# A change to a kernel

A Trainium2 kernel in Tile for eight cores. Each change is traced through the code before it is run; then its result is given, and at the end why.

## The reference

~~~python
import numpy as np
import jax
import jax.numpy as jnp
def _softmax(x, axis=-1):
    return jax.nn.softmax(x, axis=axis)
def _gelu(x):
    return jax.nn.gelu(x, approximate=True)
def _silu(x):
    return jax.nn.silu(x)
def _sigmoid(x):
    return jax.nn.sigmoid(x)
def _layernorm(x, axis=-1, eps=1e-05):
    m = jnp.mean(x, axis=axis, keepdims=True)
    v = jnp.var(x, axis=axis, keepdims=True)
    return (x - m) / jnp.sqrt(v + eps)
def _scatter_add(tgt, idx, src, axis=0):
    return tgt.at[idx].add(src)
def _segment_sum(src, seg, n):
    return jax.ops.segment_sum(src, seg, n)
kernel_name = 'mk_seq_preln_d1_jaxref_r8_60cff7'
def setup_float32(seed: int=0):
    np.random.seed(seed)
    _w = jnp.asarray
    def _L0_attn_setup():
        import jax, jax.numpy as jnp
        import numpy as np
        D_MODEL, D_STATE, BATCH, SEQ_LEN = (128, 64, 4, 512)
        key = jax.random.key(0)
        k1, k2, k3, k4 = jax.random.split(key, 4)
        x = jax.random.normal(k1, (BATCH, SEQ_LEN, D_MODEL), dtype=jnp.float32)
        A = jax.random.normal(k2, (D_STATE, D_STATE), dtype=jnp.float32) * 0.01
        B = jax.random.normal(k3, (D_STATE, D_MODEL), dtype=jnp.float32) * 0.01
        C = jax.random.normal(k4, (D_MODEL, D_STATE), dtype=jnp.float32) * 0.01
        D = jnp.ones((D_MODEL,), dtype=jnp.float32)
        return {'x': x, 'A': A, 'B': B, 'C': C, 'D': D}
    _L0_attn_in = _L0_attn_setup()
    def _L0_ffn_setup():
        import jax, jax.numpy as jnp
        import numpy as np
        B, S, H, F, E = (1, 256, 128, 256, 8)
        def _swiglu(x, wg, wu, wd):
            return jax.nn.silu(x @ wg.T) * (x @ wu.T) @ wd.T
        key = jax.random.key(0)
        ks = jax.random.split(key, 8)
        sc = 1.0 / np.sqrt(H)
        scf = 1.0 / np.sqrt(F)
        return {'hidden_states': jax.random.normal(ks[0], (B, S, H), jnp.float32), 'gate_w': jax.random.normal(ks[1], (E, H), jnp.float32) * sc, 'shared_gate': jax.random.normal(ks[2], (F, H), jnp.float32) * sc, 'shared_up': jax.random.normal(ks[3], (F, H), jnp.float32) * sc, 'shared_down': jax.random.normal(ks[4], (H, F), jnp.float32) * scf, 'r_gate': jax.random.normal(ks[5], (E, F, H), jnp.float32) * sc, 'r_up': jax.random.normal(ks[6], (E, F, H), jnp.float32) * sc, 'r_down': jax.random.normal(ks[7], (E, H, F), jnp.float32) * scf}
    _L0_ffn_in = _L0_ffn_setup()
    _d = {'L0_attn_x': _L0_attn_in['x'], 'L0_attn_A': _L0_attn_in['A'], 'L0_attn_B': _L0_attn_in['B'], 'L0_attn_C': _L0_attn_in['C'], 'L0_attn_D': _L0_attn_in['D'], 'L0_ffn_gate_w': _L0_ffn_in['gate_w'], 'L0_ffn_shared_gate': _L0_ffn_in['shared_gate'], 'L0_ffn_shared_up': _L0_ffn_in['shared_up'], 'L0_ffn_shared_down': _L0_ffn_in['shared_down'], 'L0_ffn_r_gate': _L0_ffn_in['r_gate'], 'L0_ffn_r_up': _L0_ffn_in['r_up'], 'L0_ffn_r_down': _L0_ffn_in['r_down']}
    _x0 = _d['L0_attn_x']
    _d['L0_attn_x'] = jax.random.normal(jax.random.fold_in(jax.random.key(0), 1), (16, 512, 128), dtype=_x0.dtype)
    del _x0
    return _d
def reference_float32(L0_attn_x, L0_attn_A, L0_attn_B, L0_attn_C, L0_attn_D, L0_ffn_gate_w, L0_ffn_shared_gate, L0_ffn_shared_up, L0_ffn_shared_down, L0_ffn_r_gate, L0_ffn_r_up, L0_ffn_r_down):
    def _L0_attn_ref(x, A, B, C, D):
        import jax, jax.numpy as jnp
        import numpy as np
        D_MODEL, D_STATE, BATCH, SEQ_LEN = (128, 64, 4, 512)
        a = jnp.diagonal(A)
        Bu = jnp.einsum('sd,bld->lbs', B, x)
        def step(h, bu_t):
            h = a * h + bu_t
            return (h, h)
        h0 = jnp.zeros((x.shape[0], a.shape[0]), dtype=x.dtype)
        _, hs = jax.lax.scan(step, h0, Bu)
        y = jnp.einsum('ds,lbs->bld', C, hs) + D * x
        return y
    def _L0_ffn_ref(hidden_states, gate_w, shared_gate, shared_up, shared_down, r_gate, r_up, r_down):
        import jax, jax.numpy as jnp
        import numpy as np
        B, S, H, F, E = (1, 256, 128, 256, 8)
        def _swiglu(x, wg, wu, wd):
            return jax.nn.silu(x @ wg.T) * (x @ wu.T) @ wd.T
        b, s, h = hidden_states.shape
        x = hidden_states.reshape(-1, h)
        shared_out = _swiglu(x, shared_gate, shared_up, shared_down)
        logits = x @ gate_w.T
        top_id = jnp.argmax(logits, axis=-1)
        score = jax.nn.sigmoid(jnp.max(logits, axis=-1))
        xs = x * score[:, None]
        def body(acc, ws):
            wg, wu, wd, e = ws
            xe = jnp.where((top_id == e)[:, None], xs, 0.0)
            return (acc + _swiglu(xe, wg, wu, wd), None)
        acc0 = jnp.zeros_like(x)
        routed_out, _ = jax.lax.scan(body, acc0, (r_gate, r_up, r_down, jnp.arange(E)))
        return (shared_out + routed_out).reshape(b, s, h)
    x = L0_attn_x
    x = x + _L0_attn_ref(_layernorm(x, axis=-1), L0_attn_A, L0_attn_B, L0_attn_C, L0_attn_D)
    x = x + _L0_ffn_ref(_layernorm(x, axis=-1), L0_ffn_gate_w, L0_ffn_shared_gate, L0_ffn_shared_up, L0_ffn_shared_down, L0_ffn_r_gate, L0_ffn_r_up, L0_ffn_r_down)
    return x
_drawn_inputs = setup_float32
def setup_float32(seed=0):
    import zlib
    import numpy as np
    out = dict(_drawn_inputs(seed))
    spreads = {'L0_attn_D': (1.0, 0.2)}
    factors = {'L0_attn_A': 35.827, 'L0_attn_B': 4.788, 'L0_attn_C': 4.686}
    for name, (base, spread) in spreads.items():
        noise = np.random.default_rng([zlib.crc32(name.encode()), seed]).standard_normal(out[name].shape)
        drawn = base * np.exp(spread * noise) if base else spread * noise
        out[name] = jnp.asarray(drawn.astype(out[name].dtype))
    for name, factor in factors.items():
        out[name] = (out[name] * factor).astype(out[name].dtype)
    return out
def setup_inputs():
    return {k: jnp.asarray(v).astype(jnp.bfloat16) for k, v in setup_float32(0).items()}
def reference(**inputs):
    out = reference_float32(**{k: v.astype(jnp.float32) for k, v in inputs.items()})
    return jax.tree.map(lambda v: v.astype(jnp.bfloat16), out)
~~~

## The kernel

This version passes the check below.

~~~python
from concourse import bass, mybir
from concourse.libnrt import (
    PhysicalAddress,
    get_dma_mask_from_physical,
    logical_to_physical_core_id,
)
BF = mybir.dt.bfloat16
F16 = mybir.dt.float16
F32 = mybir.dt.float32
I32 = mybir.dt.int32
AF = mybir.ActivationFunctionType
OP = mybir.AluOpType
AX = mybir.AxisListType
ET = mybir.EngineType
NE = 8
CAP = 64
CORES = 8
SHIFT = 319
BIG = 2048
def input_shard_spec():
    eight = ("core_a", "core_b", "hbm")
    four = ("core_b", "hbm")
    return {"L0_attn_x": (eight, None, None)} | {
        n: (four, None, None) for n in ("L0_ffn_r_gate", "L0_ffn_r_up", "L0_ffn_r_down")}
def phys_of(lg, node):
    return logical_to_physical_core_id(lg % 128, node, trn_type="TRN2")
def die_of(arm):
    rank = arm.logical % CORES
    base = arm.logical - rank
    first = rank - rank % 4
    return rank, base, first, [phys_of(base + first + i, arm.node_id_4) for i in range(4)]
def sent_by(arm):
    return sum(bin(get_dma_mask_from_physical(arm.pa.phys, to)).count("1") for to in die_of(arm)[3])
def kernel(tc, ins, outs):
    nc = tc.nc
    V, S, G, T, Y = nc.vector, nc.scalar, nc.gpsimd, nc.tensor, nc.sync
    x_in = ins["L0_attn_x"]
    out = outs[0]
    todo = []
    def at(t, fn, *a):
        todo.append((t, len(todo), fn, a))
    with (
        tc.sbuf_pool(name="sb", bufs=1) as sb,
        tc.tile_pool(name="psc", bufs=2, space=bass.MemoryType.PSUM) as psc,
        tc.tile_pool(name="psf", bufs=4, space=bass.MemoryType.PSUM) as psf,
        tc.tile_pool(name="psx", bufs=1, space=bass.MemoryType.PSUM) as psx,
        tc.sbuf_pool(name="rot", bufs=3) as rot,
    ):
        def st(name, shape, dt=BF):
            return sb.tile(shape, dt, name=name, tag=name)
        cnt = [0]
        def ps(pool, dt=F32):
            cnt[0] += 1
            t = pool.tile([128, 512], F32, name=f"ps{cnt[0]}", tag="t")
            return t[:] if dt == F32 else t[:].bitcast(dt)
        x_sb = st("x_sb", [128, 2, 2, 2, 128])
        for k, q in ((0, Y), (1, S)):
            q.dma_start(
                out=x_sb[:, k].rearrange("p s j d -> p s (j d)"),
                in_=x_in[:, k * 256:(k + 1) * 256, :].rearrange("s (p j) d -> p s (j d)", j=2),
            )
        own = st("own", [128, 2, 3, 256])
        for i, nm in enumerate(("L0_ffn_r_gate", "L0_ffn_r_up")):
            Y.dma_start(out=own[:, :, i], in_=ins[nm][:, :, :].rearrange("e (p j) h -> p e (j h)", j=2))
        Y.dma_start(out=own[:, :, 2], in_=ins["L0_ffn_r_down"][:, :, :].rearrange("e h f -> h e f"))
        Bn = st("Bn", [64, 128])
        Y.dma_start(out=Bn[:], in_=ins["L0_attn_B"][:, :])
        A = ins["L0_attn_A"]
        acol = st("acol", [128, 1])
        Y.dma_start(out=acol[:], in_=bass.AP(getattr(A, "tensor", A), 0, [[0, 2], [65, 64], [1, 1]]))
        C = ins["L0_attn_C"]
        Cn = st("Cn", [128, 128])
        Y.dma_start(out=Cn[:].rearrange("p (i c) -> p i c", i=2), in_=bass.AP(getattr(C, "tensor", C), 0, [[64, 128], [0, 2], [1, 64]]))
        Dcol = st("Dcol", [128, 1])
        Y.dma_start(out=Dcol[:], in_=ins["L0_attn_D"][:].rearrange("(p o) -> p o", o=1))
        gwn = st("gwn", [8, 128])
        Y.dma_start(out=gwn[:], in_=ins["L0_ffn_gate_w"][:, :])
        shr = st("shr", [128, 3, 256])
        for i, nm in enumerate(("L0_ffn_shared_gate", "L0_ffn_shared_up")):
            Y.dma_start(out=shr[:, i], in_=ins[nm][:, :].rearrange("(p j) h -> p (j h)", j=2))
        Y.dma_start(out=shr[:, 2], in_=ins["L0_ffn_shared_down"][:, :])
        epst = st("epst", [128, 1], F32)
        G.memset(epst[:], 1e-5)
        mhalf = st("mhalf", [128, 4], F32)
        G.memset(mhalf[:], -0.5)
        ones = st("ones", [128, 128])
        G.memset(ones[:], 1.0)
        onesh = st("onesh", [128, 128], F16)
        G.memset(onesh[:], 1.0)
        warm = st("warm", [128, 1], F32)
        S.activation(warm[:], epst[:], AF.Sqrt, bias=epst[:], scale=1.0)
        identb = st("identb", [128, 128], BF)
        G.affine_select(identb[:], ones[:], [[-1, 128]], OP.is_equal, 0.0, base=0, channel_multiplier=1)
        identh = st("identh", [128, 128], F16)
        G.affine_select(identh[:], onesh[:], [[-1, 128]], OP.is_equal, 0.0, base=0, channel_multiplier=1)
        us = st("us", [128, 128])
        G.affine_select(us[:], ones[:], [[1, 128]], OP.is_gt, 0.0, base=0, channel_multiplier=-1)
        w1 = st("w1", [128, 128])
        G.affine_select(w1[:], us[:], [[-1, 128]], OP.not_equal, -float(BIG), base=0, channel_multiplier=1)
        npi = st("npi", [128, 1], I32)
        G.iota(npi[:], [[0, 1]], base=SHIFT, channel_multiplier=-1)
        npm = st("npm", [128, 1], F32)
        eoff = st("eoff", [128, 4, 8])
        iota2 = st("iota2", [128, 8, CAP], F16)
        srow2 = st("srow2", [128, 2, 512], F16)
        iota = st("iota", [128, 8, CAP], F16)
        ei = st("ei", [128, 4, 8], I32)
        ioi = st("ioi", [128, 8, CAP], I32)
        def consts_late():
            G.iota(ei[:], [[0, 4], [256, 8]], base=40, channel_multiplier=0)
            G.tensor_copy(eoff[:], ei[:])
            G.iota(ioi[:], [[256, 8], [1, CAP]], base=-BIG, channel_multiplier=0)
            G.tensor_copy(iota[:], ioi[:])
            G.tensor_copy(npm[:], npi[:])
            G.tensor_scalar(npm[64:128], npm[64:128], float(CAP - 256), None, OP.add)
        class LN:
            def __init__(self, nm, src, dst):
                self.src, self.dst = src, dst
                self.stt = st(nm + "st", [128, 4, 6], F32)
                self.mv = st(nm + "mv", [128, 4, 2], F32)
                self.std = st(nm + "std", [128, 4], F32)
                self.rstd = st(nm + "rstd", [128, 4], F32)
                self.nb = st(nm + "nb", [128, 4], F32)
            def stats(self, *js):
                for j in js:
                    V.bn_stats(self.stt[:, j], self.src(j))
            def aggr(self):
                for j in range(4):
                    V.bn_aggr(self.mv[:, j], self.stt[:, j])
            def sqrt(self):
                S.activation(self.std[:], self.mv[:, :, 1], AF.Sqrt, bias=epst[:], scale=1.0)
            def recip(self, nb=True):
                V.reciprocal(self.rstd[:], self.std[:])
                if nb:
                    V.scalar_tensor_tensor(self.nb[:], self.mv[:, :, 0], -1.0, self.rstd[:], OP.mult, OP.mult)
            def rsqrt_pool(self):
                G.tensor_scalar(self.std[:], self.mv[:, :, 1], 1e-5, None, OP.add)
                G.tensor_tensor(self.rstd[:], self.std[:], mhalf[:], OP.pow)
            def nbias_pool(self):
                G.tensor_tensor(self.nb[:], self.mv[:, :, 0], self.rstd[:], OP.mult)
                G.tensor_scalar(self.nb[:], self.nb[:], -1.0, None, OP.mult)
            def nbias(self):
                V.scalar_tensor_tensor(self.nb[:], self.mv[:, :, 0], -1.0, self.rstd[:], OP.mult, OP.mult)
            def apply(self, j, e):
                if e is S:
                    S.activation(self.dst(j), self.src(j), AF.Identity, bias=self.nb[:, j:j + 1], scale=self.rstd[:, j:j + 1])
                else:
                    e.tensor_scalar(self.dst(j), self.src(j), self.mv[:, j, 0:1], self.rstd[:, j:j + 1], OP.subtract, OP.mult)
        xn = st("xn", [128, 2, 4, 128])
        xnT = st("xnT", [128, 2, 2, 256])
        hT = st("hT", [128, 512])
        smallT = st("smallT", [128, 200])
        diagD = st("diagD", [128, 128])
        BT, CT, gwT = smallT[:, 0:64], smallT[:, 64:192], smallT[:, 192:200]
        X1 = [psx.tile([128, 512], F32, name=f"X1{s}", tag=f"X1{s}") for s in range(2)]
        x2n = st("x2n", [128, 2, 4, 128])
        x2nT = st("x2nT", [128, 2, 512])
        mine = [st(f"mine{i}", [128, 768]) for i in range(2)]
        Wsh = st("Wsh", [128, 768])
        Wall = [st(f"Wall{i}", [128, 4, 768]) for i in range(2)]
        def wgu(e, i, b):
            o = i * 256 + b * 128
            return Wsh[:, o:o + 128] if e == 8 else Wall[e % 2][:, e // 2, o:o + 128]
        def wdn(e, b):
            o = 512 + b * 128
            return Wsh[:, o:o + 128] if e == 8 else Wall[e % 2][:, e // 2, o:o + 128]
        Dc32 = st("Dc32", [128, 1], F32)
        def x1blk(k, m):
            c = (k * 2 + m % 2) * 128
            return X1[m // 2][:, c:c + 128]
        def small_b():
            tp = ps(psf, BF)
            T.transpose(tp[:, 0:64], Bn[:], identb[0:64, 0:64])
            S.copy(BT, tp[:, 0:64])
        def small_d():
            V.tensor_copy(Dc32[:], Dcol[:])
            V.tensor_scalar(diagD[:], identb[:], Dc32[:, 0:1], None, OP.mult)
        def small_c():
            tp = ps(psf, BF)
            T.transpose(tp[:, 0:128], Cn[:], identb[:])
            T.transpose(tp[:, 128:136], gwn[:], identb[0:8, 0:8])
            S.copy(smallT[:, 64:200], tp[:, 0:136])
        def x1_init(s):
            T.matmul(X1[s][:], identb[:], x_sb[:, :, s].rearrange("p k j d -> p k (j d)"), start=True, stop=False,
                     skip_group_check=True)
        def xn_T(k):
            tp = ps(psc, BF)
            for m in range(4):
                T.transpose(tp[:, m * 128:(m + 1) * 128], xn[:, k, m], identb[:])
            S.copy(xnT[:, k].rearrange("d s (p j) -> d s j p", j=2), tp[:, 0:512].rearrange("d (s j p) -> d s j p", s=2, j=2))
        bus = {}
        def bu(k):
            b = bus[k] = ps(psf if k else psc)
            for s in range(2):
                T.matmul(b[64 * s:64 * s + 64, 0:256], BT, xnT[:, k, s], start=True, stop=True)
        def scan(k, lo=0, hi=256):
            c = k * 256 + lo
            V.tensor_tensor_scan(hT[:, c:k * 256 + hi], acol[:, 0:1].to_broadcast([128, hi - lo]), bus[k][:, lo:hi],
                                 0.0 if c == 0 else hT[:, c - 1:c], OP.mult, OP.add)
        def dmm(k):
            for m in range(4):
                T.matmul(x1blk(k, m), xnT[:, k, m // 2].rearrange("d (p j) -> d j p", j=2)[:, m % 2], diagD[:],
                         start=False, stop=False, skip_group_check=True)
        def cmm(k):
            for j in range(2):
                for s in range(2):
                    hv = hT[64 * s:64 * s + 64, k * 256:(k + 1) * 256].rearrange("c (p j) -> c j p", j=2)
                    T.matmul(x1blk(k, 2 * s + j), hv[:, j], CT[64 * s:64 * s + 64], start=False, stop=False,
                             skip_group_check=True)
        x2tp = {}
        def x2_T(k, s):
            tp = x2tp[k, s] = ps(psc, BF)
            for j in range(2):
                T.transpose(tp[:, j * 128:(j + 1) * 128], x2n[:, k, 2 * s + j], identb[:])
        def x2_ev(k, s, e=S):
            (S.copy if e is S else V.tensor_copy)(x2nT[:, k, s * 256:(s + 1) * 256], x2tp[k, s][:, 0:256])
        class R:
            pass
        def logits(k, r, s):
            if s == 0:
                r.lgp = ps(psc)
            for m in (2 * s, 2 * s + 1):
                T.matmul(r.lgp[:, m * 8:(m + 1) * 8], x2nT[:, k, m * 128:(m + 1) * 128], gwT, start=True, stop=True)
        def top(k, r):
            lg = r.lgp[:, 0:32].rearrange("p (m e) -> p m e", m=4)
            r.mx = st(f"mx{k}", [128, 4], F32)
            V.tensor_reduce(r.mx[:], lg, AX.X, OP.max)
            r.oh = st(f"oh{k}", [128, 4, 8])
            V.tensor_tensor(r.oh[:], lg, r.mx[:].unsqueeze(2).to_broadcast([128, 4, 8]), OP.is_equal)
        def score(k, r):
            r.th = st(f"th{k}", [128, 4], F32)
            S.activation(r.th[:], r.mx[:], AF.Tanh, scale=0.5)
        def cums(k, r):
            r.cum = ps(psc)[:, 0:32].rearrange("p (m e) -> p m e", m=4)
            T.matmul(r.cum, identb[:], eoff[:], start=True, stop=False, skip_group_check=True)
            T.matmul(r.cum, w1[:], r.oh[:], start=False, stop=False, skip_group_check=True)
            T.matmul(r.cum.rearrange("p (s j) e -> p j s e", j=2)[:, 1], ones[:],
                     r.oh[:].rearrange("p (s j) e -> p j s e", j=2)[:, 0], start=False, stop=True, skip_group_check=True)
        def slots(k, r):
            r.slot = st(f"slot{k}", [128, 4], F32)
            V.tensor_reduce(r.slot[:], r.cum, AX.X, OP.min)
            r.slh = st(f"slh{k}", [128, 4], F16)
            V.tensor_reduce(r.slh[:], r.cum, AX.X, OP.min)
            r.sc = st(f"sc{k}", [128, 4], F32)
            V.tensor_scalar(r.sc[:], r.th[:], 0.5, 0.5, OP.mult, OP.add)
            r.P = st(f"P{k}", [128, 4, 8 * CAP])
            r.srow = st(f"srow{k}", [128, 512], F16)
            r.PT = [st(f"PT{k}{s}", [128, 4, 256]) for s in range(2)]
        most = st("most", [1, 2, 16], F32)
        def counts(k, r):
            r.cn = ps(psc)[0:1, 0:16].rearrange("p (s e) -> p s e", s=2)
            for j in range(2):
                T.matmul(r.cn, ones[:, 0:1], r.oh[:].rearrange("p (s j) e -> p j s e", j=2)[:, j], start=(j == 0),
                         stop=(j == 1), skip_group_check=True)
        def counts_ev(k, r):
            S.copy(most[:, k], r.cn.rearrange("p s e -> p (s e)"))
        full = st("full", [1, 1], I32)
        def flag():
            V.tensor_reduce(full[:], most[:].rearrange("p k c -> p (k c)"), AX.X, OP.max)
        over = {}
        def load_flag():
            over["n"] = nc.values_load(full[0:1, 0:1], engines=[ET.PE, ET.DVE, ET.Activation, ET.Pool, ET.SP], min_val=0, max_val=256)
        def srows(k, r):
            srp = ps(psc)
            for m in range(4):
                T.matmul(srp[:, m * 128:(m + 1) * 128], r.slh[:, m:m + 1].to_broadcast([128, 128]), identh[:], start=True,
                         stop=True)
            S.activation(r.srow[:], srp, AF.Identity, bias=npm[:], scale=1.0)
        def mkP(k, r, s, iota=iota):
            for m in (2 * s, 2 * s + 1):
                V.tensor_scalar(r.P[:, m], iota[:].rearrange("p e r -> p (e r)"), r.slot[:, m:m + 1], r.sc[:, m:m + 1],
                                OP.is_equal, OP.mult)
        def mkPT(k, r, s):
            for c in range(4):
                V.tensor_scalar(r.PT[s][:, c], r.srow[:, s * 256:(s + 1) * 256], float(512 * c - BIG + SHIFT), None, OP.is_equal)
        def w_gu(src, dst):
            tp = ps(psf, BF)
            for i in range(2):
                for j in range(2):
                    o = i * 256 + j * 128
                    T.transpose(tp[:, o:o + 128], src[:, i, j * 128:(j + 1) * 128], identb[:])
            S.copy(dst[:, 0:512], tp[:, 0:512])
        def w_dn(src, dst):
            tp = ps(psf, BF)
            for j in range(2):
                T.transpose(tp[:, j * 128:(j + 1) * 128], src[:, 2].rearrange("d (q j) -> d j q", j=2)[:, j], identb[:])
            S.copy(dst[:, 512:768], tp[:, 0:256])
        def share(i):
            for arm in tc.SwitchCoreId([ET.Pool], n=512):
                rank, base, first, peers = die_of(arm)
                for to in peers:
                    pa = PhysicalAddress.from_phys(to)
                    cc.remote_dma(Wall[i][:, rank - first], mine[i][:], remote_sem=cc.sems[4 + i], pid=pa.pnc,
                                  routing_id=pa.rid, dma_engine_mask=get_dma_mask_from_physical(arm.pa.phys, to),
                                  local_sem=cc.sems[6])
                cc.wait_inc(cc.sems[4 + i], sent_by(arm), acquire=[Wall[i][:]])
        recv = [st(f"recv{q}", [128, 8, 256]) for q in range(4)]
        class F:
            o, bank, bank2 = "", None, None
        def gather(f):
            f.gp = f.bank or ps(psf)
            for j in range(2):
                m = f.s * 2 + j
                T.matmul(f.gp, x2n[:, f.k, m], f.r.P[:, m], start=(j == 0), stop=(j == 1))
        def gather_ev(f):
            f.xs = rot.tile([128, 8 * CAP], BF, name=f"xs{f.q}", tag="xs" + f.o, bufs=2)
            S.copy(f.xs[:], f.gp)
        def sh_mm(f):
            f.sp = [ps(psf), ps(psf)]
            for i in range(2):
                for b in range(2):
                    T.matmul(f.sp[i][:, b * 256:(b + 1) * 256], wgu(8, i, b),
                             x2nT[:, f.k, f.s * 256:(f.s + 1) * 256], start=True, stop=True)
        def sh_silu(f):
            f.sg = rot.tile([128, 512], BF, name=f"sg{f.q}", tag="sg", bufs=2)
            S.activation(f.sg[:], f.sp[0], AF.Silu)
        def sh_mul(f):
            f.sa = rot.tile([128, 512], BF, name=f"sa{f.q}", tag="sa", bufs=2)
            V.tensor_tensor(f.sa[:], f.sg[:], f.sp[1], OP.mult)
        def sh_dn(f):
            for j in range(2):
                for b in range(2):
                    T.matmul(x1blk(f.k, f.s * 2 + j), f.sa[:, b * 256 + j * 128:b * 256 + (j + 1) * 128], wdn(8, b),
                             start=False, stop=False, skip_group_check=True)
        def gu_mm(f, c):
            f.gu[c] = f.bank or ps(psf)
            for i in range(2):
                for e2 in range(2):
                    e = 2 * c + e2
                    for b in range(2):
                        o = ((i * 2 + e2) * 2 + b) * CAP
                        T.matmul(f.gu[c][:, o:o + CAP], wgu(e, i, b), f.xs[:, e * CAP:(e + 1) * CAP],
                                 start=True, stop=True)
        def silu_table():
            S.activation(warm[:], epst[:], AF.Silu)
        def gu_silu(f, c):
            f.rg[c] = rot.tile([128, 256], BF, name=f"rg{f.q}{c}", tag="rg" + f.o, bufs=4)
            S.activation(f.rg[c][:], f.gu[c][:, 0:256], AF.Silu)
        def gu_mul(f, c):
            f.ra[c] = rot.tile([128, 256], BF, name=f"ra{f.q}{c}", tag="ra" + f.o, bufs=4)
            V.tensor_tensor(f.ra[c][:], f.rg[c][:], f.gu[c][:, 256:512], OP.mult)
        def dn_mm(f, c):
            if c == 0:
                f.yp = f.bank2 or ps(psc)
            for b in range(2):
                for e2 in range(2):
                    o = (e2 * 2 + b) * CAP
                    T.matmul(f.yp[64 * e2:64 * e2 + 64, c * 128:(c + 1) * 128], f.ra[c][:, o:o + CAP], wdn(2 * c + e2, b),
                             start=(b == 0), stop=(b == 1), skip_group_check=True)
        def y_ev(f):
            f.y = rot.tile([128, 512], BF, name=f"y{f.q}", tag="y" + f.o, bufs=2)
            S.copy(f.y[:], f.yp)
        def ungather(f):
            for c in range(4):
                for j in range(2):
                    T.matmul(x1blk(f.k, f.s * 2 + j), f.r.PT[f.s][:, c, j * 128:(j + 1) * 128], f.y[:, c * 128:(c + 1) * 128],
                             start=False, stop=(c == 3), skip_group_check=True)
        def fin(f):
            S.copy(recv[f.q][:, 0], X1[f.s][:, f.k * 256:(f.k + 1) * 256])
        def overflow():
            banks = ps(psf), ps(psf)
            V.tensor_copy(iota2[:], iota[:])
            for k in range(2):
                V.tensor_copy(srow2[:, k], r[k].srow[:])
            with tc.For_i(0, 256 // CAP - 1, 1):
                V.tensor_scalar(iota2[:], iota2[:], float(CAP), None, OP.add)
                V.tensor_scalar(srow2[:], srow2[:], -float(CAP), None, OP.add)
                for q in range(4):
                    f = F()
                    f.o, f.q, f.k, f.s = "o", f"o{q}", q // 2, q % 2
                    f.gu, f.rg, f.ra = {}, {}, {}
                    f.bank, f.bank2 = banks
                    f.r = R()
                    f.r.slot, f.r.sc, f.r.srow = r[f.k].slot, r[f.k].sc, srow2[:, f.k]
                    f.r.P = rot.tile([128, 4, 8 * CAP], BF, name=f"Po{q}", tag="Po", bufs=1)
                    f.r.PT = {f.s: rot.tile([128, 4, 256], BF, name=f"PTo{q}", tag="PTo", bufs=1)}
                    mkP(f.k, f.r, f.s, iota2)
                    mkPT(f.k, f.r, f.s)
                    gather(f)
                    gather_ev(f)
                    for c in range(4):
                        gu_mm(f, c)
                        gu_silu(f, c)
                        gu_mul(f, c)
                        dn_mm(f, c)
                    y_ev(f)
                    ungather(f)
        l1 = [LN(f"l1{k}", lambda m, k=k: x_sb[:, k, m // 2, m % 2], lambda m, k=k: xn[:, k, m]) for k in range(2)]
        l2 = [LN(f"l2{k}", lambda m, k=k: x1blk(k, m), lambda m, k=k: x2n[:, k, m]) for k in range(2)]
        r = [R(), R()]
        consts_late()
        at(2.4, l1[0].stats, 0, 1, 2, 3)
        at(2.9, x1_init, 0)
        at(3.2, l1[0].aggr)
        at(3.3, l1[0].sqrt)
        at(3.4, w_gu, own[:, 0], mine[0])
        at(3.45, w_dn, own[:, 0], mine[0])
        at(3.51, l1[1].stats, 0, 1)
        at(3.9, l1[0].recip, False)
        at(4.0, l1[0].apply, 3, G)
        for m in range(3):
            at(4.1 + m * .22, l1[0].apply, m, V)
        at(4.15, small_b)
        at(4.8, l1[1].stats, 2, 3)
        at(5.0, xn_T, 0)
        at(5.02, x1_init, 1)
        at(5.05, share, 0)
        at(5.2, l1[1].aggr)
        at(5.5, l1[1].sqrt)
        at(5.6, bu, 0)
        at(5.62, small_c)
        at(5.65, small_d)
        at(5.7, l1[1].recip, False)
        at(5.95, scan, 0)
        at(6.3, dmm, 0)
        at(6.35, l1[1].apply, 2, G)
        at(6.36, l1[1].nbias)
        at(6.4, l1[1].apply, 1, S)
        at(6.41, l1[1].apply, 3, S)
        at(6.5, l1[1].apply, 0, V)
        at(6.75, cmm, 0)
        at(8.2, share, 1)
        at(7.0, l2[0].stats, 0, 1, 2, 3)
        at(7.05, xn_T, 1)
        at(8.15, w_gu, own[:, 1], mine[1])
        at(8.16, w_dn, own[:, 1], mine[1])
        at(7.6, bu, 1)
        at(7.8, l2[0].aggr)
        at(8.1, l2[0].sqrt)
        at(8.7, l2[0].recip)
        for j in (0, 1):
            at(8.8 + j * .3, l2[0].apply, j, V)
            at(8.8 + j * .3, l2[0].apply, 2 + j, S)
        at(9.11, x2_T, 0, 0)
        at(9.41, x2_T, 0, 1)
        at(9.15, scan, 1)
        at(9.2, x2_ev, 0, 0, V)
        at(9.5, x2_ev, 0, 1, V)
        at(9.45, silu_table)
        at(9.61, logits, 0, r[0], 0)
        at(9.62, logits, 0, r[0], 1)
        at(9.63, dmm, 1)
        at(9.75, top, 0, r[0])
        at(9.9, score, 0, r[0])
        at(10.0, cums, 0, r[0])
        at(10.05, cmm, 1)
        at(10.1, w_gu, shr, Wsh)
        at(10.15, w_dn, shr, Wsh)
        at(10.2, slots, 0, r[0])
        at(10.5, mkP, 0, r[0], 0)
        at(10.6, l2[1].stats, 0, 1, 2, 3)
        at(10.7, l2[1].aggr)
        at(10.75, l2[1].rsqrt_pool)
        at(11.9, mkP, 0, r[0], 1)
        at(10.76, l2[1].nbias_pool)
        for j in (0, 1):
            at(14.21 + j * .02, l2[1].apply, j, V)
            at(13.7 + j * .02, l2[1].apply, 2 + j, S)
        at(13.8, srows, 0, r[0])
        at(14.5, x2_T, 1, 0)
        at(14.8, x2_T, 1, 1)
        at(14.7, x2_ev, 1, 0)
        at(14.9, x2_ev, 1, 1)
        at(15.01, logits, 1, r[1], 0)
        at(15.02, logits, 1, r[1], 1)
        at(15.05, top, 1, r[1])
        at(15.06, score, 1, r[1])
        at(15.35, cums, 1, r[1])
        at(15.36, slots, 1, r[1])
        at(15.4, counts, 1, r[1])
        at(15.41, counts_ev, 1, r[1])
        at(13.6, counts, 0, r[0])
        at(13.65, counts_ev, 0, r[0])
        at(15.45, flag)
        at(18.7, srows, 1, r[1])
        D = 3.5
        for q in range(4):
            f = F()
            f.q, f.k, f.s = q, q // 2, q % 2
            f.r = r[f.k]
            f.gu, f.rg, f.ra = {}, {}, {}
            b = 12.2 + q * D
            if q > 1:
                at(b - D + 1.3, mkP, f.k, f.r, f.s)
            at(b + 3.3, mkPT, f.k, f.r, f.s)
            at(b, gather, f)
            at(b + .1, gather_ev, f)
            at(b + .3, sh_mm, f)
            at(b + .5, sh_silu, f)
            at(b + 1.4, sh_mul, f)
            for c in range(4):
                at(b + 1.1 + .3 * c, gu_mm, f, c)
                at(b + 1.4 + .3 * c, gu_silu, f, c)
                at(b + 1.7 + .35 * c, gu_mul, f, c)
                at(b + D + .05 + .02 * c, dn_mm, f, c)
            at(b + 2.4, sh_dn, f)
            at(b + D + .3, y_ev, f)
            at(b + D + 1.3, ungather, f)
            at(b + D + 1.9, fin, f)
        with tc.collective(replica_groups=[list(range(8))], shared_outs=[r[:] for r in recv] + [w[:] for w in Wall], sems=7) as cc:
            with tc.manual_schedule(engines={ET.PE, ET.DVE, ET.Activation, ET.Pool}):
                for _, _, fn, a in sorted(todo, key=lambda z: z[:2]):
                    fn(*a)
            def deliver():
                for arm in tc.SwitchCoreId([ET.Pool, ET.SP], n=512):
                    rank = arm.logical % CORES
                    base = arm.logical - rank
                    node = arm.node_id_4
                    dst = phys_of(base, node)
                    cc.wait_inc(cc.sems[6], 2 * sent_by(arm), acquire_for_writing=[m[:] for m in mine], block_collective=True)
                    if rank:
                        pa = PhysicalAddress.from_phys(dst)
                        mask = get_dma_mask_from_physical(arm.pa.phys, dst)
                        for q in range(4):
                            cc.remote_dma(recv[q][:, rank], recv[q][:, 0], remote_sem=cc.sems[q],
                                          pid=pa.pnc, routing_id=pa.rid, dma_engine_mask=mask)
                    else:
                        total = sum(bin(get_dma_mask_from_physical(phys_of(base + r, node), dst)).count("1") for r in range(1, CORES))
                        ov = out[:, :, :].rearrange("(r s) (k p j) d -> k s p r (j d)", s=2, k=2, j=2)
                        for q in range(4):
                            cc.wait_inc(cc.sems[q], total, acquire=[recv[q][:, 1:8]])
                            Y.dma_start(out=ov[q // 2, q % 2], in_=recv[q][:])
            load_flag()
            with tc.If(over["n"] > CAP - 40) as more:
                overflow()
                for q in range(4):
                    S.copy(recv[q][:, 0], X1[q % 2][:, q // 2 * 256:(q // 2 + 1) * 256])
                deliver()
            with more.Else():
                deliver()
~~~

## The check

Each version is built for the chip and then run in the instruction-level simulator with its race detector on. The run must end, and the outputs must be finite and agree with the reference within bounds. A version can fail by a data race, a semaphore race, a deadlock, NaN or inf, wrong values, a read of memory that it has not written, or a refusal by the build. The simulator fills memory that was never written with NaN and refuses most reads of bytes that still belong to an earlier tile. Tile gives a tile its slot at its first write; tiles of one tag take their slots in the order in which the code first writes them, while other ready work may be reordered; a deadlock over slots is found when the kernel is built. The race detector takes semaphore waits and drains, with what follows from them, as order. Queue order serves between TensorE's matmuls and transposes, except in the row-tile case below; on another engine it does not order a compute instruction's write after an earlier compute instruction's read, whatever the distance. It also counts as data races, when nothing orders them, two engines on one PSUM bank and 32-partition quadrant, reads included; two matmuls from different row tiles of one tiling mode into one bank and quadrant; and two Pool instructions in which different Q7 cores both read or both write the same 16 partitions, the cores being counted from each operand's start partition. A wait on an engine's compute instruction covers its earlier compute instructions. Most reads of SBUF or PSUM bytes last written under another tensor's name are refused, padding included.

## Change 1, to the kernel above

~~~diff
--- before.py
+++ after.py
@@ -107,7 +107,7 @@
         ei = st("ei", [128, 4, 8], I32)
         ioi = st("ioi", [128, 8, CAP], I32)
         def consts_late():
-            G.iota(ei[:], [[0, 4], [256, 8]], base=40, channel_multiplier=0)
+            G.iota(ei[:], [[0, 4], [256, 8]], base=0, channel_multiplier=0)
             G.tensor_copy(eoff[:], ei[:])
             G.iota(ioi[:], [[256, 8], [1, CAP]], base=-BIG, channel_multiplier=0)
             G.tensor_copy(iota[:], ioi[:])
@@ -498,7 +498,7 @@
             at(b + D + 1.3, ungather, f)
             at(b + D + 1.9, fin, f)
         with tc.collective(replica_groups=[list(range(8))], shared_outs=[r[:] for r in recv] + [w[:] for w in Wall], sems=7) as cc:
-            with tc.manual_schedule(engines={ET.PE, ET.DVE, ET.Activation, ET.Pool}):
+            if True:
                 for _, _, fn, a in sorted(todo, key=lambda z: z[:2]):
                     fn(*a)
             def deliver():
@@ -521,7 +521,7 @@
                             cc.wait_inc(cc.sems[q], total, acquire=[recv[q][:, 1:8]])
                             Y.dma_start(out=ov[q // 2, q % 2], in_=recv[q][:])
             load_flag()
-            with tc.If(over["n"] > CAP - 40) as more:
+            with tc.If(over["n"] > CAP) as more:
                 overflow()
                 for q in range(4):
                     S.copy(recv[q][:, 0], X1[q % 2][:, q // 2 * 256:(q // 2 + 1) * 256])
~~~

### Trace

1. Hunks in order.
   - Hunk 1 sets the `ei` iota base from 40 to 0. It touches `eoff`, and through it `cum`, `slot`, `slh`, `P`, `srow` and `PT`.
   - Hunk 2 replaces `tc.manual_schedule(...)` by `if True:`. It touches the issue order of every `todo` entry, the tags of `psc` (2), `psf` (4) and `rot`, the two `X1` banks, and both `share` blocks.
   - Hunk 3 raises the branch threshold from 24 to 64.

2. Slot arithmetic. `w1[p,j]` is 1 for p<j, -2048 on the diagonal and 0 elsewhere. For a token's own expert, `cum` = 256e + rank - 2048; for other experts it is at least 0, so the `min` picks the own expert. At e=0, rank 0 it gives -2048. At e=7, rank 255 it gives -1. Both are exact in fp16. `eoff` entries 0, 256, ..., 1792 are exact in bf16.

3. Does `iota` still match? It holds 256e + r - 2048 for r in 0..63. Base 40 left only ranks 0..23 matching (slots 40..63); base 0 matches ranks 0..63. Threshold 24 was right for the old base and 64 is right for the new one. A count of exactly 64 uses ranks 0..63, so `> CAP` has no off-by-one.

4. Ungather side. `srow` = slot + 319 - p for p<64, with a further -192 for p≥64. The target is 512c - 1729. For p=0, c=0, slot -2048 gives -1729, a match. For p=64, c=0, slot -1792 gives -1729, also a match. The minimum is -2048 (p=127) and the maximum 318, all exact in fp16.

5. If some count exceeds 64, `overflow` runs `256 // CAP - 1` = 3 trips and covers ranks 64..127, 128..191 and 192..255. `srow2` may fall to -2240 and round there, but targets start at -1729. Both branches give every token its expert.

6. Hunk 2: could slots deadlock without the manual order? Live `psc` tiles in code order: `xn_T` 5.0 closes in place; `bus[0]` 5.6 to 5.95; `x2tp` 9.11 to 9.2 and 9.41 to 9.5; `lgp` 9.61 to 9.75; `cum` 10.0 to 10.2; `x2tp` for k=1 14.5 to 14.7 and 14.8 to 14.9; `yp` 15.75 to 16.0. No more than two are live.

7. `psf`: `bus[1]` lives 7.6 to 9.15 beside `w_gu` and `w_dn`, so two or three. For q=0, `sp` takes two at 12.5, `gu0` one more at 13.3; `sh_mul` at 13.6 precedes `gu_mm` 1; at 14.2 `gu1`, `gu2`, `gu3` are live. The maximum stays within four, so the earliest unscheduled instruction always finds a slot.

8. `rot`: `ra` has 4 buffers; q=0's four are read from 15.75 and q=1's first is written at 17.4. `xs` has 2 and its last read for q=0 is at 14.2. No cycle.

9. Could reordering spoil accumulation bits? In `X1`, only `x1_init` has `start=True`, and it covers the whole bank; every later matmul overlaps it. `cum` starts over all 32 columns first. `gather` and `cn` own their banks. `lgp`, `srp` and `gu` groups are single matmuls.

10. `yp` is the delicate one: `start=(b == 0)` for c=1 clears the bits of the bank's quadrants, as the Trainium skill's PSUM page says. Were it moved between b=0 and b=1 of c=0, a partial sum would be lost. Both b matmuls of one c and one e2 need the same `ra[c]` and the same Wall tile, so they become ready together, ahead of c=1 in priority, and same-bank TensorE pairs keep queue order. `overflow` uses the same function outside the manual block, though its shared `f.bank` staggers the c values.

11. Row tiles: `cmm` uses row tile 0 only for `X1[0]` and row tile 64 only for `X1[1]`, so a new order brings no cross-row-tile pair into one bank. `dn_mm` has K=128 throughout.

12. Two engines in one bank: `l2.stats` and `l2.apply` on V and S read `X1`. These accesses are tracked per bank and serialized by generated waits, not by the manual order.

13. `share`: the Pool wait on `cc.sems[4 + i]` needs peers' sends, which need `mine[i]` from `own` through PE and ACT. Neither depends on Pool work behind the wait. `acquire=[Wall[i][:]]` orders the `gu_mm` reads. Increment counts are unchanged, and `deliver` still waits for `2 * sent_by(arm)`.

14. Weighing: the constants of hunks 1 and 3 agree with each other, and no dependency rested on the manual order alone. The riskiest place is the `yp` bank with its repeated starts, closed by the equal readiness of both b matmuls and same-bank queue order. How the builder schedules around `SwitchCoreId` is not printed. The forecast is a pass.

Verdict before the run: it passes the check (chance of passing: 77 in 100).

### Result

The version passed the check.

## Why change 1 passed

A near version gave wrong values:

~~~text
AssertionError: relative error 9.090985e-02 > 2e-2
assert 0.0909098489736955 < 0.02
~~~

From that version to this one:

~~~diff
--- before.py
+++ after.py
@@ -108,5 +108,5 @@
         ioi = st("ioi", [128, 8, CAP], I32)
         def consts_late():
-            G.iota(ei[:], [[0, 4], [256, 8]], base=40, channel_multiplier=0)
+            G.iota(ei[:], [[0, 4], [256, 8]], base=0, channel_multiplier=0)
             G.tensor_copy(eoff[:], ei[:])
             G.iota(ioi[:], [[256, 8], [1, CAP]], base=-BIG, channel_multiplier=0)
@@ -499,5 +499,5 @@
             at(b + D + 1.9, fin, f)
         with tc.collective(replica_groups=[list(range(8))], shared_outs=[r[:] for r in recv] + [w[:] for w in Wall], sems=7) as cc:
-            with tc.manual_schedule(engines={ET.PE, ET.DVE, ET.Activation, ET.Pool}):
+            if True:
                 for _, _, fn, a in sorted(todo, key=lambda z: z[:2]):
                     fn(*a)
@@ -522,5 +522,5 @@
                             Y.dma_start(out=ov[q // 2, q % 2], in_=recv[q][:])
             load_flag()
-            with tc.If(over["n"] > 256) as more:
+            with tc.If(over["n"] > CAP) as more:
                 overflow()
                 for q in range(4):
~~~

The easiest place to break is the pair formed by the slot base and the overflow threshold. The rule comes from the code. `mkP` matches only `iota`, which holds 256e + r - 2048 for r from 0 to 63. With `base=0`, a token of rank r gets slot 256e + r - 2048, so ranks 0 to 63 are served. `over["n"] > CAP` sends every larger count to `overflow`, whose three trips serve ranks 64 to 255.

The near version shows what the pair prevents. With `base=40` the first pass serves only ranks 0 to 23, and `over["n"] > 256` can never be true, because a count covers 256 tokens. Eight experts share those 256 tokens, so some expert gets at least 32 and its ranks from 24 up find no slot in its own block. Their routed term is lost, and the message reports a relative error of 9.09e-02 against 2e-2. Finite wrong values fit dropped tokens. The message does not name the tokens. The schedule line differs too, but nothing in it removes a token.

Dropping `manual_schedule` left the values right in this build. Dependencies through tiles are still tracked. The matmuls of each PSUM group write one tile, and between TensorE instructions on one bank queue order serves, except in the row-tile case.

On a chip. No chip run of this version is shown, and a pass in the simulator leaves that open.

The trace in hindsight. The forecast was right. Step 3 decided it, with step 5 for the larger counts: base 0 with threshold 64, base 40 with threshold 24.

Step 13 is false in "the Pool wait on `cc.sems[4 + i]`": that `wait_inc` lacks `block_collective=True`, so it executes nothing and holds no engine. Later accesses to `Wall[i]` wait for the count. The conclusion of no cycle stands.

Step 7's "`sh_mul` at 13.6 precedes `gu_mm` 1" rests on two keys that are equal up to floating-point rounding. Either order keeps at most four tiles live.

Step 10's "become ready together" is a guess about the scheduler, and step 14 admits that the treatment of `SwitchCoreId` is not printed. The pass shows only that neither did harm in this build in the simulator; it does not show that the matmuls became ready together.

Step 6's list is incomplete: it leaves out `xn_T` at 7.05, `cn` at 13.6 and 15.4, `srp` at 13.8 and 18.7, `lgp` and `cum` for k=1, and the later `yp` tiles. Each is read out soon after it is written, so the limit of two stands.

Step 3's "Base 40 left only ranks 0..23 matching" is not exact. With base 40, ranks from 216 up of experts 0 to 6 would match the next expert's block, and threshold 24 does not cure that. The change to base 0 removes this case.

To carry over. When a change moves a slot base or an overflow threshold, compute which ranks the first pass really matches and check that the branch fires for every larger count.
